# A change to a kernel

A Trainium2 kernel in raw Bass. Each change is traced through the code before it is run; then its result is given, and at the end why.

## The inputs

The reference program's inputs, by name, type and shape:

~~~text
x: float32 [64, 32, 256]
ctx_1024: float32 [64, 257, 256]
mask_BxS2_bf1: bool [64, 257]
L0_xattn_ln_x_g: float32 [256]
L0_xattn_ln_x_b: float32 [256]
L0_xattn_ln_l_g: float32 [256]
L0_xattn_ln_l_b: float32 [256]
L0_xattn_qn_g: float32 [64]
L0_xattn_kn_g: float32 [64]
L0_xattn_Wq: float32 [256, 1024]
L0_xattn_Wkv: float32 [256, 2048]
L0_xattn_Wout: float32 [1024, 256]
L0_xattn_bout: float32 [256]
L0_attn_Wq: float32 [256, 256]
L0_attn_Wk: float32 [256, 256]
L0_attn_Wv: float32 [256, 256]
L0_attn_Wo: float32 [256, 256]
L0_attn_qn_w: float32 [16]
L0_attn_kn_w: float32 [16]
L0_ffn_gate_w: float32 [256, 64]
L0_ffn_shared_gate_w: float32 [256, 1]
L0_ffn_shared_gate_up_w: float32 [256, 1024]
L0_ffn_shared_down_w: float32 [512, 256]
L0_ffn_expert_gate_up_w: float32 [64, 256, 256]
L0_ffn_expert_down_w: float32 [64, 128, 256]
L1_xattn_wq: float32 [256, 16, 64]
L1_xattn_wk: float32 [256, 16, 64]
L1_xattn_wv: float32 [256, 16, 64]
L1_xattn_wo: float32 [16, 64, 256]
L1_xattn_bo: float32 [256]
L1_attn_c_attn_w: float32 [768, 256]
L1_attn_c_attn_b: float32 [768]
L1_attn_q2l_w: float32 [32, 16]
L1_attn_q2l_b: float32 [32]
L1_attn_kv2l_w: float32 [32, 16]
L1_attn_kv2l_b: float32 [32]
L1_attn_l2o_w: float32 [16, 32]
L1_attn_l2o_b: float32 [16]
L1_attn_wqk_w: float32 [32, 32]
L1_attn_wqk_b: float32 [32]
L1_attn_cproj_w: float32 [256, 256]
L1_attn_cproj_b: float32 [256]
L1_ffn_weight: float32 [256, 256]
L1_ffn_aux_weight1: float32 [256, 256]
L1_ffn_aux_weight2: float32 [256, 256]
L1_ffn_bias: float32 [256]
~~~

## The kernel

This version passes the check below. Parts that the changes do not touch are left out, as marked.

~~~python
from collections import namedtuple
from contextlib import ExitStack, contextmanager
import numpy as np
import concourse.bass as bass
from concourse import mybir
F32 = mybir.dt.float32
BF16 = mybir.dt.bfloat16
U32 = mybir.dt.uint32
F32R = mybir.dt.float32r
U8 = mybir.dt.uint8
ALU = mybir.AluOpType
ACT = mybir.ActivationFunctionType
AX = mybir.AxisListType
P = 128
B, S, D = 64, 32, 256
NT = B * S // P
BT = P // S
FC = D // P
# ... lines 19 to 25 left out
NG = B // GB
# ... lines 27 to 38 left out
        self.nc, self.dram, self.used = nc, dram, []
        self.all = ctx.enter_context(nc.psum_tensor("banks", [P, 8, 512], F32))
        self.bank = [self.all[:, 2 * i:2 * i + 2, :] for i in range(4)]
        self.X = ctx.enter_context(nc.sbuf_tensor("residual", [P, NT, D], F32))
        self.ident = ctx.enter_context(nc.sbuf_tensor("ident", [P, P], F32))
# ... lines 44 to 54 left out
    def memory(self):
        with ExitStack() as stack:
            yield stack
# ... lines 58 to 60 left out
    def psum(self, i):
        return self.bank[i // 2][:, i % 2, :]
    def buffers(self, stack, **shapes):
        made = {}
        for name, (shape, dtype) in shapes.items():
            made[name] = stack.enter_context(self.nc.sbuf_tensor(f"{name}_{self.nc.next_id()}", shape, dtype))
        return named(made)
    def sems(self, stage, names):
        return named({n: self.semaphore(f"{stage}_{n}") for n in names.split()})
    def several(self, stage, name, count):
        return [self.semaphore(f"{stage}_{name}{i}") for i in range(count)]
# ... lines 72 to 76 left out
def row_stats(nc, dve, rows, stats, mean_var, stats_done, aggr_done, base=0):
# ... lines 78 to 87 left out
    def __init__(self, kit, stage, stack):
        self.kit, self.nc = kit, kit.nc
        self.m = kit.buffers(stack, stats=([P, 6], F32), pair=([P, 2], F32), mv=([P, NT, 2], F32), rstd=([P, NT], F32))
        self.s = kit.sems(f"{stage}_norm", "stats aggr kept eps rstd passed passed_pool")
# ... lines 92 to 99 left out
    def root(self, pool, first, count, calls):
        pool.wait_ge(self.s.kept, first + count)
        part = slice(first, first + count)
        inv_root(self.nc, pool, self.kit.neg_half[:, 0:count], self.m.rstd[:, part], self.m.mv[:, part, 1], 1.0, LN_EPS, ALU.add, self.s.eps, calls + 1, self.s.rstd)
    def ready(self, dve, count=1):
        dve.wait_ge(self.s.rstd, count)
    def rows(self, out, n, rstd=None):
        rstd = self.m.rstd[:, bass.ds(n, 1)] if rstd is None else rstd
        return self.nc.vector.tensor_scalar(out, self.kit.X[:, n, :], self.m.mv[:, n, 0:1], rstd, ALU.subtract, ALU.mult)
# ... lines 109 to 119 left out
def past(engine, sem, value):
    if not isinstance(value, int) or value > 0:
        engine.wait_ge(sem, value)
# ... lines 123 to 128 left out
        self.kit, self.weights = kit, weights
# ... lines 130 to 149 left out
        for at, rows in ((0, d.lat_hi_b[n]), (S, d.lat_lo_b[n]), (2 * S, d.lat_hi_b[n]), (PARTS * S, d.last_parts[n])):
            engine.dma_start(self.m.tails[at:at + rows.shape[0], j % 2, :].bitcast(F32), rows).then_inc(self.stack_in[j % 2], 16)
def keyed_vector(front, dve):
    kit, nc, m, s, wk = front.kit, front.kit.nc, front.m, front.s, front.weights.mk
# ... lines 154 to 192 left out
    kit, nc, m, s, wk = front.kit, front.kit.nc, front.m, front.s, front.weights.mk
# ... lines 194 to 209 left out
    return named(dict(rstd=rstd, key_norms=key_norms, last_key=last_key))
def keyed_scalar(front, act):
    kit, nc, m, s, wk = front.kit, front.kit.nc, front.m, front.s, front.weights.mk
# ... lines 213 to 238 left out
    kit, nc, m, s, wk = front.kit, front.kit.nc, front.m, front.s, front.weights.mk
# ... lines 240 to 297 left out
    return named(dict(rows_T=rows_T, keys=keys, key_sums=key_sums, sums_T=sums_T, norms_T=norms_T, spread=spread))
def latent_queries(kit, cross, front, ahead):
    nc, d = kit.nc, kit.dram
    X = kit.X
# ... lines 302 to 318 left out
        s = kit.sems("lat", "norm_in w_in wk_in last_in valid_in half set ident16 stats aggr eps r1 r1sq var2 r2 r gain cent ln_ready hi lo lnT_ps lnT k_ps k_sq k_copied kss "
                     "q_ps q_sq q_copied qss rq_scaled rq rk_scaled rk qh kh qT_ps qT_low qT_high kT_ps kT last_cent passed lastn last_hi last3 lastT_ps lastT kl_ps kl_sq "
                     "kl_copied kl_ss rkl_scaled rkl klh klT_ps klT masked mask_out last_out sel_in high split")
        x_in = kit.several("lat", "x_in", XP)
        ln_stored, qT_stored, kT_stored = kit.pair("lat", "ln_stored"), kit.pair("lat", "qT_stored"), kit.pair("lat", "kT_stored")
        def past(engine, sem, value):
            if not isinstance(value, int) or value > 0:
                engine.wait_ge(sem, value)
        with nc.Block(no_gpsimd_drain=True) as block:
# ... lines 328 to 330 left out
                def rows(i):
                    part = slice(i * NT // XP, (i + 1) * NT // XP)
                    sp.dma_start(X[:, part, :], x_tiles[:, part, :]).then_inc(x_in[i], 16)
# ... lines 334 to 613 left out
                def rows_T(n, k):
                    act.wait_ge(s.lnT_ps, n + 1)
                    nc.scalar.copy(m.lnT[:, k].rearrange("p f t -> p (f t)"), kit.psum(0)[:, 0:FC * P]).then_inc(s.lnT, 1)
# ... lines 617 to 643 left out
                def last_rows():
                    act.wait_ge(s.lastn, 1)
                    for i in range(2):
                        nc.scalar.copy(m.last3[:, i, :], m.lastn[:]).then_inc(s.last_hi, 1)
                    act.wait_ge(s.lastT_ps, 1)
                    nc.scalar.copy(m.lastT[:], kit.psum(0)[:, 0:FC * B].rearrange("p (f t) -> p f t", f=FC)).then_inc(s.lastT, 1)
# ... lines 650 to 704 left out
                def rows_T(n, k):
                    pe.wait_ge(s.ln_ready, n + 1)
                    past(pe, s.lnT, n)
                    for f in range(FC):
                        mm = nc.tensor.transpose(kit.psum(0)[:, f * P:(f + 1) * P], m.ln[:, k, f * P:(f + 1) * P], kit.ident[:])
                    mm.then_inc(s.lnT_ps, 1)
                def product(lhsT, rows, bank, w, done):
                    for half in range(2):
                        for f in range(FC):
                            mm = nc.tensor.matmul(kit.psum(bank + half)[0:rows, :], lhsT[:, f, :], w[:, f, half * 512:(half + 1) * 512], start=(f == 0), stop=(f == FC - 1))
                    mm.then_inc(done, 1)
# ... lines 716 to 808 left out
class CrossWeights:
    def __init__(self, kit, stack, stage, keyed):
        self.kit, self.keyed = kit, keyed
        self.m = kit.buffers(stack, wv=([P, FC, INNER], F32), wo=([P, NP_, D], F32), bo=([P, D], F32))
        if keyed:
            self.mk = kit.buffers(stack, wk_hi=([P, FC, INNER], F32R), wk_lo=([P, FC, INNER], F32R), sel=([P, 2, P], BF16),
                                  g_x=([P, D], F32), b_x=([P, D], F32), heads=([P, 2, S], F32))
            self.loaded, self.count = kit.semaphore(f"{stage}_loaded"), 16 * 6
        else:
            self.mp = kit.buffers(stack, wkT=([P, NP_, D], F32))
            self.first, self.first_count = kit.semaphore(f"{stage}_first"), 16 * 2
            self.loaded, self.count = kit.semaphore(f"{stage}_loaded"), 16 * 2
# ... lines 821 to 835 left out
def cross_keyed(kit, stage, weights, front, plain, after):
    nc, d = kit.nc, kit.dram
    X, wm, wk = kit.X, weights.m, weights.mk
    RB, QB, KEYS, ROWS, TAIL, NK = front.RB, front.QB, front.KEYS, front.ROWS, front.TAIL, front.NK
# ... lines 840 to 863 left out
        with nc.Block(no_gpsimd_drain=True) as block:
# ... lines 865 to 1189 left out
def cross_plain(kit, stage, kept, weights, plain, norm, turning, after):
    nc, d = kit.nc, kit.dram
    X, wm, wkT = kit.X, weights.m, weights.mp.wkT
    RB, TB = 4, 4
    HALF = HC // 2
    GN = GT // P
    with kit.memory() as st:
# ... lines 1197 to 1219 left out
        def past(engine, sem, value):
            if value > 0:
                engine.wait_ge(sem, value)
# ... lines 1223 to 1227 left out
        with nc.Block(no_gpsimd_drain=True) as block:
            @block.sync
            def _(sp):
                def rows(n):
                    past(sp, s.diff, n - RB + 1)
                    sp.dma_start(m.rows[:, n % RB], d.ctx[n, 0:KF * P, :].rearrange("(c p) d -> p c d", p=P)).then_inc(rows_in[n % RB], 16)
                    sp.dma_start(m.last[:, n % RB, :], d.ctx[n, KF * P:CTX, :].to_broadcast([P, D])).then_inc(rows_in[n % RB], 16)
                    past(sp, s.mix1, n - TB + 1)
                    sp.dma_start(m.rowsT[:, n % TB], d.ctxT[n].rearrange("(f p) k -> p f k", p=P)).then_inc(rowsT_in[n % TB], 16)
# ... lines 1237 to 1247 left out
            def _(dve):
# ... lines 1249 to 1315 left out
                def last(g):
# ... lines 1317 to 1328 left out
                    if g + 1 < NG:
                        for i in range(GN):
                            after.tile(dve, g * GN + i, s.x_add, g * GN + i + 1)
# ... lines 1332 to 1349 left out
            def _(pool):
# ... lines 1351 to 1360 left out
                def bias(g):
                    for i in range(GN):
                        t = g * GN + i
                        pool.wait_ge(s.xl, t + 1)
                        nc.gpsimd.tensor_tensor(X[:, t, :], X[:, t, :], wm.bo[:], ALU.add).then_inc(s.biased, 1)
# ... lines 1366 to 1377 left out
                def ahead(g, j):
# ... lines 1379 to 1414 left out
            def _(act):
                def rows_T(u, tiles):
                    act.wait_ge(s.xlT_ps, u + 1)
                    nc.scalar.copy(m.xlT[:, :, span(tiles)], kit.psum(6).rearrange("p (f t) -> p f t", f=FC)[:, :, span(tiles)]).then_inc(s.xlT, 1)
# ... lines 1419 to 1434 left out
                def mixed(n, j):
                    for f, done in enumerate((s.mix0, s.mix1)):
                        act.wait_ge(s.mix_ps, n * FC + (f + 1))
                        nc.scalar.activation(m.mix[:, f, :, j * S:(j + 1) * S], kit.bank[3][:, f, :].rearrange("p (h q) -> p h q", h=H), ACT.Identity,
                                             bias=m.rowsT[:, n % TB, f, CTX - 1:CTX]).then_inc(done, 1)
# ... lines 1440 to 1463 left out
                def last(g):
# ... lines 1465 to 1483 left out
            def _(pe):
# ... lines 1485 to 1558 left out
                def project(g):
                    pe.wait_ge(s.mix0, (g + 1) * GB)
                    pe.wait_ge(s.mix1, (g + 1) * GB)
                    for i in range(NP_ // 2):
                        if i >= 2:
                            pe.wait_ge(s.o_dve if i % 2 else s.o_act, g * (NP_ // 4) + i // 2)
                        for pr in (2 * i, 2 * i + 1):
                            for half in range(2):
                                h = 2 * pr + half
                                for f in range(FC):
                                    mm = nc.tensor.matmul(spread[half * DH:(half + 1) * DH, i % 2, (pr % 2) * GT:(pr % 2 + 1) * GT],
                                                          wm.wv[:, f, h * DH:(h + 1) * DH], m.mix[:, f, h, :], start=(f == 0), stop=(f == FC - 1),
                                                          skip_group_check=True)
# ... lines 1572 to 1621 left out
class PlainWeights:
    rotary = False
    def __init__(self, kit, stack, later, queries_in):
        self.kit, self.flat = kit, kit.buffers(later, flat=([P, FC * 4 * D], F32)).flat
        gain = kit.buffers(stack, gain=([P, 2, 2], F32)).gain
        cut = FC * 3 * D
        self.m = named({"w": self.flat[:, 0:cut].rearrange("p (f n) -> p f n", f=FC), "wo": self.flat[:, cut:].rearrange("p (f n) -> p f n", f=FC), "gain": gain})
        self.queries, self.queries_in = self.flat[:].rearrange("p (f n) -> p f n", f=FC), queries_in
        self.zeroed, self.loaded, self.count = kit.semaphore("plain_zeroed"), kit.semaphore("plain_loaded"), 16 * (4 + 4 * BT)
    def zero(self, pool):
        self.kit.nc.gpsimd.memset(self.m.gain[:], 0.0).then_inc(self.zeroed, 1)
    def load(self, engine):
# ... lines 1634 to 1644 left out
class RotaryWeights:
    rotary = True
    def __init__(self, kit, stack):
        self.kit = kit
        self.m = kit.buffers(
            stack, wo=([P, FC, D], F32), bo=([P, D], F32), cos=([P, 16], F32), sin=([P, 2, 16], F32), causal=([P, S], F32), wqk=([P, P], F32), wqkb=([P, 1], F32),
            w=([P, FC, QKV], F32), b=([P, QKV], BF16))
        self.zeroed, self.loaded, self.count = kit.semaphore("rotary_zeroed"), kit.semaphore("rotary_loaded"), 16 * (5 + 8)
# ... lines 1653 to 1655 left out
    def load(self, engine):
# ... lines 1657 to 1664 left out
class RotaryProducts:
    def __init__(self, kit, stack, weights):
        self.kit, self.out = kit, weights
        self.m = kit.buffers(
            stack, cw=([P, 6, D], F32), cb=([P, 6], F32), rep=([P, 2, 32], F32), bd=([P, 2, 8, 32], F32), blk=([P, P], F32),
            kvr=([32, 8, 16], F32), lor=([32, 8, 16], F32), kvb=([32, 1], F32), qlb=([P, 32], F32), klb=([P, 32], F32), lob=([P, 16], F32),
            cbb=([P, 6, P], F32), bdv=([P, P], F32), kvbb=([32, P], F32), b=([P, QKV], F32), rest=([P, QKV], F32), high=([P, QKV], BF16), mid=([P, QKV], BF16))
        self.count = 16 * 11
        self.s = kit.sems("rotary_w", "loaded m2_ps bd bdv cbb out_ps out0 out1 ready high rest mid parts")
    def load(self, engine):
# ... lines 1675 to 1683 left out
        nc, kit, m, s, w = self.kit.nc, self.kit, self.m, self.s, self.out.m.w
# ... lines 1685 to 1696 left out
        nc, kit, s, w = self.kit.nc, self.kit, self.s, self.out.m.w
# ... lines 1698 to 1702 left out
        nc, kit, m, s = self.kit.nc, self.kit, self.m, self.s
# ... lines 1704 to 1710 left out
    def high(self, act):
        nc, m, s, bias = self.kit.nc, self.m, self.s, self.out.m.b
# ... lines 1713 to 1716 left out
    def rest(self, dve):
# ... lines 1718 to 1721 left out
    def mid(self, act):
        nc, m, s, bias = self.kit.nc, self.m, self.s, self.out.m.b
# ... lines 1724 to 1726 left out
    def low(self, dve):
        nc, m, s, bias = self.kit.nc, self.m, self.s, self.out.m.b
# ... lines 1729 to 1732 left out
    def products(self, pe):
        nc, kit, m, s = self.kit.nc, self.kit, self.m, self.s
# ... lines 1735 to 1739 left out
        def rows(c):
            return m.bdv[:] if c >= 4 else m.bd[:, c // 2].rearrange("p a b -> p (a b)")
# ... lines 1742 to 1749 left out
        for c in range(6):
            wide = P if c >= 4 else 256
            out = kit.psum(1 + c // 2)[:, (c % 2) * wide:(c % 2 + 1) * wide]
            mm = nc.tensor.matmul(out, m.cbb[:, c, :], rows(c), start=True, stop=(c < 4))
# ... lines 1754 to 1760 stand in the diff
    LS = S ** -0.5
    EV = D // H
    VB = 5
    QK = 1024 if rotary else 512
    WIDTH, PARTS_Q = (2 * H * S, 1) if rotary else (2 * H * 16, 2)
    GN = GT // P
    with kit.stage() as st:
        m = kit.buffers(
            st, xl=([P, 2, D], F32), xlT=([P, 2, FC, P], F32), qk=([P, 2, WIDTH], F32), v=([P, VB, H, S], F32), qkT=([P, 2, WIDTH], F32), qT=([P, 2, H * S], F32),
            score=([P, H, S], F32), top=([P, H], F32), prob=([P, H, S], F32), mass=([P, H], F32), rmass=([P, H], F32), pT=([P, 2, H, S], F32), yT=([P, FC, P], F32))
        if rotary:
            r = kit.buffers(st, one=([P, P], BF16), causal=([P, HC, S], BF16),
                            lat=([P, 2 * H, S], F32), turn=([P, 2 * H, S], F32), qb=([P, 1], F32))
# ... lines 1774 to 1777 left out
        s = kit.sems(stage, "zero one masked gain qb xl xlT_ps xlT qk_ps v_ps sq raw v ss scaled rss lat cosed turned qk qkT qrT_ps qT s_ps "
# ... lines 1779 to 1784 left out
        def past(engine, sem, value):
            if value > 0:
                engine.wait_ge(sem, value)
        def steps(step):
            for n in range(-6, NT + 1):
                step(n, lambda i: 0 <= n + i < NT)
        with nc.Block(no_gpsimd_drain=True) as block:
# ... lines 1792 to 1797 stand in the diff
                def rows(n):
                    past(dve, s.xlT_ps, n - 1)
                    norm.rows(m.xl[:, n % 2, :], n).then_inc(s.xl, 1)
                def key_sums(n):
                    dve.wait_ge(s.sq, n + 1)
                    past(dve, s.rss, n)
                    nc.vector.tensor_reduce(r.ss[:], r.sq[:].rearrange("p (h e) -> p h e", e=16), AX.X, ALU.add).then_inc(s.ss, 1)
                def cosines(n):
                    past(dve, s.qkT, n - 1)
                    for done, i in ((0, 1), (1, 0)):
                        dve.wait_ge(s.qk_ps, n * 2 + i + 1)
                        if done:
                            dve.wait_ge(s.lat, n * 2 + 1)
                        nc.vector.tensor_tensor(m.qk[:, n % 2, i * H * S:(i + 1) * H * S].rearrange("p (h i e) -> p h i e", h=H, e=2),
                                                kit.psum(2 + i).rearrange("p (h i e) -> p h i e", h=H, e=2),
                                                wm.cos[:].unsqueeze(1).unsqueeze(3).to_broadcast([P, H, 16, 2]), ALU.mult).then_inc(s.cosed, 1)
# ... lines 1814 to 1828 left out
                def shifted(n):
                    dve.wait_ge(s.s_ps, n + 1)
                    nc.vector.tensor_reduce(m.top[:].rearrange("p (a c) -> p a c", a=BT), score, AX.X, ALU.max).then_inc(s.top, 1)
                    dve.wait_ge(s.top, n + 1)
                    past(dve, s.p, n)
                    nc.vector.tensor_tensor(m.score[:].rearrange("p (a c) k -> p a c k", a=BT), score,
                                            m.top[:].rearrange("p (a c) -> p a c", a=BT).unsqueeze(3).to_broadcast([P, BT, HC, S]), ALU.subtract).then_inc(s.shift, 1)
                def softmax(n):
                    dve.wait_ge(s.p, n + 1)
                    nc.vector.tensor_reduce(m.mass[:], m.prob[:], AX.X, ALU.add).then_inc(s.mass, 1)
# ... lines 1839 to 1843 left out
                    past(dve, s.y_ps, n - 1)
                    nc.vector.transpose(m.pT[:, n % 2].rearrange("p h q -> p (h q)"), m.prob[:].rearrange("p h k -> p (h k)")).then_inc(s.pT, 1)
                def add(n):
                    dve.wait_ge(s.o_ps, n + 1)
# ... lines 1848 to 1858 stand in the diff
                        add(n - 1)
                    if has(1):
                        softmax(n + 1)
                    if has(6):
                        if n + 6 == NT - GN:
                            norm.ready(dve, NG)
# ... lines 1865 to 1873 left out
                    if n == -2:
                        for t in range(NT - GN, NT):
                            norm.tile(dve, t)
                def constants():
                    dve.wait_ge(weights.loaded, weights.count)
                    if rotary:
                        nc.vector.tensor_scalar(r.qb[:], wm.wqkb[:], LS, None, ALU.mult).then_inc(s.qb, 1)
                        nc.vector.tensor_copy(r.causal[:], wm.causal[:].unsqueeze(1).to_broadcast([P, HC, S])).then_inc(s.masked, 1)
# ... lines 1882 to 1887 stand in the diff
                    if rotary:
                        pool.wait_ge(s.lat, n * 2 + 2)
                        past(pool, s.qk, n)
                        lat, turn = (x[:].rearrange("p h (i e) -> p h i e", e=2) for x in (r.lat, r.turn))
                        for e in range(2):
                            nc.gpsimd.tensor_tensor(turn[:, :, :, e], lat[:, :, :, 1 - e], wm.sin[:, e, :].unsqueeze(1).to_broadcast([P, 2 * H, 16]), ALU.mult).then_inc(s.turned, 1)
# ... lines 1894 to 1897 left out
                def bias(n):
                    pool.wait_ge(s.xl, n + 1)
                    nc.gpsimd.tensor_tensor(X[:, n, :], X[:, n, :], wm.bo[:], ALU.add).then_inc(s.biased, 1)
                def step(n, has):
                    if rotary and has(2):
                        bias(n + 2)
                    if has(4):
                        inner(n + 4)
                    if n == 0:
# ... lines 1907 to 1912 stand in the diff
                pool.wait_ge(s.xl, 2)
# ... lines 1914 to 1919 stand in the diff
                    act.wait_ge(s.xlT_ps, n + 1)
                    past(act, s.qk_ps, (n - 1) * (2 if rotary else 1))
                    nc.scalar.copy(m.xlT[:, n % 2].rearrange("p f t -> p (f t)"), kit.psum(0)[:, 0:D]).then_inc(s.xlT, 1)
                def inner(n):
                    if rotary:
                        past(act, s.turned, n * 2)
                        for i in range(2):
                            act.wait_ge(s.qk_ps, n * 2 + i + 1)
                            if i == 1:
                                act.wait_ge(s.cosed, n * 2 + 1)
                            nc.scalar.copy(r.lat[:, i * H:(i + 1) * H, :], kit.psum(2 + i).rearrange("p (h l) -> p h l", h=H)).then_inc(s.lat, 1)
# ... lines 1931 to 1945 left out
                def queries(n):
# ... lines 1947 to 1952 left out
                    else:
                        act.wait_ge(s.qkT, n + 1)
                        for half in range(2):
                            nc.scalar.activation(m.qT[:, n % 2, half * D:(half + 1) * D], m.qkT[:, n % 2, 0:D], ACT.Identity, scale=r.gain[:, half:half + 1]).then_inc(s.qT, 1)
# ... lines 1957 to 1960 left out
                def mix_T(n):
                    act.wait_ge(s.y_ps, n + 1)
                    past(act, s.o_ps, n)
                    nc.scalar.copy(m.yT[:].rearrange("p f (b q) -> p b f q", b=BT), mixed).then_inc(s.yT, 1)
                def step(n, has):
                    if not rotary and has(2):
                        queries(n + 2)
                    if has(1):
                        exps(n + 1)
                    if has(5):
# ... lines 1971 to 1976 stand in the diff
                        mix_T(n)
                    if rotary and has(4):
# ... lines 1979 to 1989 stand in the diff
                    pe.wait_ge(s.xl, n + 1)
                    past(pe, s.xlT, n)
                    for f in range(FC):
                        mm = nc.tensor.transpose(kit.psum(0)[:, f * P:(f + 1) * P], m.xl[:, n % 2, f * P:(f + 1) * P], kit.ident[:])
                    mm.then_inc(s.xlT_ps, 1)
                def product(out, n, columns, bias):
                    if rotary:
                        nc.tensor.matmul(out, r.one[:], wm.b[:, columns], start=True, stop=False)
                    for f in range(FC):
                        mm = nc.tensor.matmul(out, m.xlT[:, n % 2, f, :], w[:, f, columns], start=(f == 0 and not rotary), stop=(f == FC - 1))
                    return mm
                def values(n):
                    pe.wait_ge(s.xlT, n + 1)
# ... lines 2003 to 2048 left out
                def mix(n, more):
# ... lines 2050 to 2059 left out
                    mm.then_inc(s.y_ps, 1)
                def output(n):
# ... lines 2062 to 2065 left out
                    for f in range(FC):
                        mm = nc.tensor.matmul(kit.psum(1)[:, 0:D], m.yT[:, f, :], wm.wo[:, f, :], start=(f == 0), stop=(f == FC - 1))
                    mm.then_inc(s.o_ps, 1)
                def step(n, has):
                    if has(1):
                        scores(n + 1)
                    if has(5):
# ... lines 2073 to 2078 stand in the diff
                        values(n + 4)
                    if has(0):
                        mix(n, has(1))
                    if rotary and has(4):
# ... lines 2083 to 2088 stand in the diff
                        extra.second_product(pe)
                if rotary:
# ... lines 2091 to 2096 stand in the diff
        self.m = kit.buffers(stack, wT=([P, FC, D], F32), a1T=([P, FC, D], F32), a2=([P, FC, D], F32), b=([P, D], F32), a12=([P, FC, D], F32), w=([P, FC, D], F32))
        self.loaded, self.count = kit.semaphore("map_loaded"), 64
        self.a12_ps, self.a12, self.w_ps, self.w = (kit.semaphore(f"map_{n}") for n in ("a12_ps", "a12", "w_ps", "w"))
        self.bank = [kit.psum(6), kit.psum(7)]
    def load(self, engine):
        m, d = self.m, self.kit.dram
# ... lines 2103 to 2105 left out
    def product(self, lhsT, rhs, bank, done):
        for i in range(FC):
            for f in range(FC):
                mm = self.kit.nc.tensor.matmul(bank[:, i * D:(i + 1) * D], lhsT[:, f, i * P:(i + 1) * P], rhs[:, f, :], start=(f == 0), stop=(f == FC - 1))
        mm.then_inc(done, 1)
    def first_product(self, pe):
        pe.wait_ge(self.loaded, self.count)
        self.product(self.m.a1T, self.m.a2, self.bank[0], self.a12_ps)
    def second_product(self, pe):
        pe.wait_ge(self.a12, 1)
        self.product(self.m.wT, self.m.a12, self.bank[1], self.w_ps)
    def first_copy(self, act):
        act.wait_ge(self.a12_ps, 1)
        self.kit.nc.scalar.copy(self.m.a12[:], self.bank[0].rearrange("p (f n) -> p f n", f=FC)).then_inc(self.a12, 1)
# ... lines 2120 to 2201 stand in the diff
GS = 512
EB, OB = 7, 8
class MixtureWeights:
    def __init__(self, kit, stack):
        self.kit = kit
        self.m = kit.buffers(stack, wg=([P, FC, E_ + 1], F32), sgu=([P, FC, 2 * IS], F32), sd=([P, IS // P, D], F32), before=([P, P], F32),
                             rank=([P, NT], F32), first=([P, E_], F32), anti=([P, P], F32))
        self.loaded, self.count = kit.semaphore("moe_loaded"), 112
    def load(self, engine):
        m, d = self.m, self.kit.dram
# ... lines 2212 to 2215 left out
class ExpertWeights:
    def __init__(self, kit, stack):
        self.kit = kit
        m = kit.buffers(stack, wgu=([P, E_ // 2, FC, 2 * I_], F32), wd=([I_, E_ // 2, D], F32))
        self.wgu, self.wd = m
        self.loaded, self.count = kit.semaphore("experts_early"), 2 * 16 * (E_ // 2)
# ... lines 2222 to 2225 left out
class RoutedRows:
    def __init__(self, kit, stack):
        self.kit = kit
        self.m = kit.buffers(stack, flat=([P, EB * ROUTED], F32))
        self.rows = self.m.flat[:].rearrange("p (b c) -> p b c", b=EB)
        self.rows_in = kit.several("exp", "rows_in", EB)
# ... lines 2232 to 2240 left out
def route(kit, weights, norm, kept, early, routed):
    nc, d = kit.nc, kit.dram
    X = kit.X
    GN, GT_, ROUNDS = NT // 4, 4, CAP // 8
    HALF = GN // 2
    SN, RT = IS // P, 8
    RING = {use: i for i, use in enumerate(
        [("rows", 0, 0), ("rows", 0, 1), ("rows", 1, 0), ("rows", 1, 1), ("rows", 2, 0), ("rows", 2, 1), ("keys", 0), ("rows", 3, 0), ("rows", 3, 1), ("keys", 1), ("keys", 2), ("keys", 3)])}
    with kit.stage() as st:
        wm = weights.m
        m = kit.buffers(
            st, ones=([P, P], BF16), before=([P, P], BF16), xlT=([P, FC, B * S], F32), logit=([P, NT, E_ + 1], F32), best=([P, NT, TOPK], F32),
            rest=([P, GT_, E_], F32), chosen=([P, NT, E_], BF16), keep=([P, GT_, E_], F32), place=([P, GT_, E_], F32), far=([P, E_], F32), spot=([P, GT_, TOPK], F32),
# ... lines 2254 to 2257 left out
        stored = kit.several("moe", "stored", RT)
        share = m.logit[:, :, 0:E_]
        rows_ = routed.m.flat[:, 0:RT * D].rearrange("p (t d) -> p t d", t=RT)
        with nc.Block(no_gpsimd_drain=True) as block:
            @block.sync
            def _(sp):
# ... lines 2264 to 2274 left out
            def _(dve):
                def group(g):
                    return slice(GT_ * g, GT_ * g + GT_)
                def rows(first, count):
                    if first >= RT:
                        dve.wait_ge(s.ring_ps, RING["rows", (first + count - RT) // GT_ - 1, 1] + 1)
                    for n in range(first, first + count):
                        if n >= RT:
                            dve.wait_ge(stored[n % RT], 16 * (n // RT))
                        norm.rows(rows_[:, n % RT, :], n).then_inc(s.xl, 1)
# ... lines 2285 to 2337 left out
                norm.tile(dve, NT - 1)
# ... lines 2339 to 2401 left out
            def _(pool):
# ... lines 2403 to 2419 left out
            def _(act):
                def rows_T(g, half):
                    use, n = RING["rows", g, half], GT_ * g + 2 * half
                    act.wait_ge(s.ring_ps, use + 1)
                    nc.scalar.copy(m.xlT[:, :, n * P:(n + 2) * P], kit.psum(use % 2).rearrange("p (f t) -> p f t", f=FC)).then_inc(s.ring, 1)
# ... lines 2425 to 2467 left out
            def _(pe):
# ... lines 2469 to 2579 left out
def experts(kit, kept, weights, routed, plain):
    nc, d = kit.nc, kit.dram
    TURN = E_ // 2
    with kit.memory() as st:
        m = kit.buffers(
            st, rowsT=([P, 2, FC, CAP], F32), silu=([I_, 2, CAP], F32), hidT=([I_, 2, CAP], F32),
            out=([CAP, OB, D], F32), zero=([2, D], F32))
        s = kit.sems("exp", "zero zero_out rT_ps rT gu_ps silu hid y_ps out")
        rows, rows_in, stored = routed.rows, routed.rows_in, kit.several("exp", "stored", OB)
# ... lines 2589 to 2591 left out
        with nc.Block(no_gpsimd_drain=True) as block:
            @block.sync
            def _(sp):
# ... lines 2595 to 2608 left out
            def _(pool):
                for e in range(EB, E_):
                    pool.wait_ge(s.out, e - EB + 1)
                    routed.fetch(kept, e)
            @block.vector
            def _(dve):
# ... lines 2615 to 2631 left out
            def _(act):
                def rows_T(e):
                    act.wait_ge(s.rT_ps, e + 1)
                    if e >= 2:
                        act.wait_ge(s.gu_ps, e - 1)
                    nc.scalar.copy(m.rowsT[:, e % 2].rearrange("p f t -> p (f t)"), kit.psum(e % 2)[:, 0:FC * CAP]).then_inc(s.rT, 1)
# ... lines 2638 to 2651 left out
            def _(pe):
                def rows_T(e):
                    pe.wait_ge(rows_in[e % EB], 16 * (e // EB + 1))
                    if e >= 2:
                        pe.wait_ge(s.rT, e - 1)
                    for f in range(FC):
                        mm = nc.tensor.transpose(kit.psum(e % 2)[:, f * CAP:(f + 1) * CAP], rows[:, e % EB, f * P:(f + 1) * P], kit.ident[:])
                    mm.then_inc(s.rT_ps, 1)
# ... lines 2660 to 2686 left out
def build(nc, dram):
    d = dram
    with ExitStack() as ctx:
        kit = Kit(nc, ctx, dram)
        with kit.stage() as outer:
            norms = named({stage: Norm(kit, stage, outer) for stage in ("sa0", "moe", "lq1", "sa1", "map")})
            queries_in = kit.semaphore("queries_in")
            kept = kit.buffers(outer, token=([CAP, E_], U32), address=([P, NT, TOPK], U32))
            with kit.stage() as st:
                plain = PlainWeights(kit, st, outer, queries_in)
                with kit.stage() as inner:
# ... lines 2698 to 2700 left out
                    latent_queries(kit, cross, front, lambda engine: cross.load(engine, d.Wkv[:, INNER:2 * INNER], d.Wout, d.bout))
                    cross_keyed(kit, "xa0", cross, front, plain, norms.sa0)
                mix = MixtureWeights(kit, st)
                self_attention(kit, "sa0", plain, norms.sa0, mix.load, None, norms.moe)
                mixture(kit, kept, mix, norms.moe, plain)
            with kit.stage() as st:
                turning = RotaryWeights(kit, st)
# ... lines 2708 to 2716 stand in the diff
    a = {k: np.asarray(v) for k, v in inputs.items()}
    x0, s0, f0, x1, s1, f1 = (f"L{i}_{n}_" for i in range(2) for n in ("xattn", "attn", "ffn"))
    row = np.arange(P)
    freq = np.outer(row % S, 1.0 / 10000.0 ** (np.arange(0, 32, 2, dtype=np.float32) / np.float32(32))).astype(np.float32)
    constants = {
        "ident": np.eye(P), "sel": (row[:, None, None] % DH < 24) & (row[:, None, None] % 8 == BT * np.arange(2)[None, :, None] + row[None, None, :] // S),
        "heads": np.arange(S)[None, None, :] == 2 * np.arange(2)[None, :, None] + row[:, None, None] // DH,
        "cos": np.cos(freq), "sin": np.stack([-np.sin(freq), np.sin(freq)], 1),
# ... lines 2725 to 2749 left out
    handles["out_tiles"] = out.rearrange("(t p) d -> t p d", p=P)
    for i in ("hi", "lo"):
        lat = nc.dram_tensor(f"scratch_lat_{i}", (B * S, D), F32, kind="Internal").ap()
# ... lines 2753 to 2758 left out
    handles["routed"] = nc.dram_tensor("scratch_routed", (B * S, ROUTED), F32, kind="Internal").ap()
# ... lines 2760 to 2765 left out
~~~

## The check

Each version is built for the chip and then run in the instruction-level simulator with its race detector on. The run must end, and the outputs must be finite and agree with the reference within bounds. A version can fail by a data race, a semaphore race, a deadlock, NaN or inf, wrong values, a read of memory that it has not written, or a refusal by the build. The simulator fills memory that was never written with NaN and refuses most reads of bytes that still belong to an earlier tile.

## Change 1, to the kernel above

~~~diff
--- before.py
+++ after.py
@@ -1754,7 +1754,7 @@
             if c >= 4:
                 mm = nc.tensor.matmul(out, m.kvbb[:], m.lor[:].rearrange("p a b -> p (a b)"), start=False, stop=True)
         mm.then_inc(s.out_ps, 1)
-def self_attention(kit, stage, weights, norm, ahead, extra, after):
+def self_attention(kit, stage, weights, norm, ahead, extra, after, last=None):
     nc = kit.nc
     X = kit.X
     rotary, wm = weights.rotary, weights.m
@@ -1792,6 +1792,8 @@
             @block.sync
             def _(sp):
                 ahead(sp)
+                if last is not None:
+                    last.store(sp)
             @block.vector
             def _(dve):
                 norm.ready(dve, NG - 1)
@@ -1848,11 +1850,13 @@
                     if rotary:
                         dve.wait_ge(s.biased, n + 1)
                     nc.vector.tensor_tensor(X[:, n, :], X[:, n, :], kit.psum(1)[:, 0:D], ALU.add).then_inc(s.x_add, 1)
-                    if n + 1 < NT:
+                    if n + 1 < NT or last is not None:
                         after.tile(dve, n, s.x_add, n + 1)
                 def step(n, has):
                     if n == -4:
                         constants()
+                    if last is not None and n == NT:
+                        last.last_rows(dve, NT - 2)
                     if has(1):
                         shifted(n + 1)
                     if has(-1):
@@ -1882,6 +1886,10 @@
                     else:
                         nc.vector.scalar_tensor_tensor(r.gain[:], wm.gain[:, 0], 16 ** -0.5, wm.gain[:, 1], ALU.mult, ALU.mult).then_inc(s.gain, 1)
                 steps(step)
+                if last is not None:
+                    last.last_rows(dve, NT - 1)
+                    last.last_total(dve, last.last - 2)
+                    last.last_total(dve, last.last - 1)
             @block.gpsimd
             def _(pool):
                 def inner(n):
@@ -1907,6 +1915,16 @@
                         norm.root(pool, NT - GN, GN, NG - 1)
                     if has(-2) and n % GN == 1:
                         after.root(pool, n - 3, GN, (n - 3) // GN)
+                        if last is not None:
+                            last.rows(pool, n - 3)
+                            last.rows(pool, n - 2)
+                    if last is not None:
+                        if n == 1:
+                            last.bias(pool)
+                        if n == NT:
+                            after.root(pool, NT - 2, 1, NG - 1)
+                        if NT - 4 < n < NT:
+                            last.total(pool, n - NT + 3)
                 if rotary:
                     nc.gpsimd.memset(r.one[:], 1.0).then_inc(s.one, 1)
                     pool.wait_ge(weights.loaded, weights.count)
@@ -1914,6 +1932,12 @@
                 nc.gpsimd.memset(m.v[:, 0], 0.0).then_inc(s.zero, 1)
                 nc.gpsimd.memset(m.v[:, 1:VB], 0.0).then_inc(s.zero, 1)
                 steps(step)
+                if last is not None:
+                    last.total(pool, 3)
+                    last.total(pool, 4)
+                    after.root(pool, NT - 1, 1, NG)
+                    last.total(pool, 5)
+                    last.total(pool, 6)
             @block.scalar
             def _(act):
                 def rows_T(n):
@@ -1971,6 +1995,11 @@
                         rows_T(n + 5)
                     if rotary and has(2):
                         queries(n + 2)
+                    if last is not None and NT - 5 < n < NT:
+                        last.copy(act, n - NT + 5)
+                    if last is not None and n == NT - 1:
+                        last.tanh(act, 3)
+                        last.copy(act, 5)
                     if not rotary and has(4):
                         values(n + 4)
                     if has(0):
@@ -1979,11 +2008,23 @@
                         values(n + 4)
                     if has(4):
                         inner(n + 4)
+                    if last is not None and n == NT - 5:
+                        last.copy(act, 0)
+                    if last is not None and NT - 5 < n < NT:
+                        last.tanh(act, n - NT + 4 if n < NT - 1 else 4)
                     if extra is not None and n == -4:
                         extra.first_copy(act)
                     if extra is not None and n == -3:
                         extra.second_copy(act)
                 steps(step)
+                if last is not None:
+                    last.copy(act, 6)
+                    last.tanh(act, 5)
+                    last.copy(act, 7)
+                    last.tanh(act, 6)
+                    last.copy(act, 8)
+                    last.tanh(act, 7)
+                    last.tanh(act, 8)
             @block.tensor
             def _(pe):
                 def rows_T(n):
@@ -2073,6 +2114,11 @@
                         rows_T(n + 5)
                     if has(-1):
                         output(n - 1)
+                    if last is not None and NT - 5 < n < NT:
+                        last.rows_T(pe, n - NT + 5)
+                    if last is not None and n == NT - 1:
+                        last.product(pe, r.one[:], 3)
+                        last.rows_T(pe, 5)
                     if rotary and has(2):
                         latent_T(n + 2, has(3))
                     if not rotary and has(4):
@@ -2083,6 +2129,16 @@
                         values(n + 4)
                     if has(4):
                         project(n + 4)
+                    if last is not None and n == NT - 5:
+                        pe.wait_ge(s.xlT, NT)
+                        last.rows_T(pe, 0)
+                    if last is not None and NT - 5 < n < NT:
+                        if n == NT - 4:
+                            pe.wait_ge(s.cosed, 2 * NT)
+                            pe.wait_ge(s.lat, 2 * NT)
+                        if n == NT - 2:
+                            pe.wait_ge(s.qT, NT)
+                        last.product(pe, r.one[:], n - NT + 4 if n < NT - 1 else 4)
                     if extra is not None and n == -4:
                         extra.first_product(pe)
                     if extra is not None and n == -3:
@@ -2091,6 +2147,14 @@
                     pe.wait_ge(s.one, 1)
                 pe.wait_ge(weights.loaded, weights.count)
                 steps(step)
+                if last is not None:
+                    last.rows_T(pe, 6)
+                    last.product(pe, r.one[:], 5)
+                    last.rows_T(pe, 7)
+                    last.product(pe, r.one[:], 6)
+                    last.rows_T(pe, 8)
+                    last.product(pe, r.one[:], 7)
+                    last.product(pe, r.one[:], 8)
 class MapWeights:
     def __init__(self, kit, stack):
         self.kit = kit
@@ -2120,82 +2184,103 @@
     def second_copy(self, act):
         act.wait_ge(self.w_ps, 1)
         self.kit.nc.scalar.copy(self.m.w[:], self.bank[1].rearrange("p (f n) -> p f n", f=FC)).then_inc(self.w, 1)
-def tanh_map(kit, weights, norm):
-    nc, d = kit.nc, kit.dram
-    X = kit.X
-    TB, AHEAD = 4, 3
-    with kit.memory() as st:
-        wm = weights.m
-        m = kit.buffers(st, xl=([P, TB, D], F32), xlT=([P, TB, FC, P], F32), h=([P, TB, D], F32), y=([P, TB, D], F32), out=([P, TB, D], F32))
-        s = kit.sems("map", "xl xlT_ps xlT h_ps h y out")
-        stored = kit.several("map", "stored", TB)
-        def past(engine, sem, value):
-            if value > 0:
-                engine.wait_ge(sem, value)
-        with nc.Block(no_gpsimd_drain=True) as block:
-            @block.sync
-            def _(sp):
-                for n in range(NT):
-                    sp.wait_ge(s.out, n + 1)
-                    sp.dma_start(d.out_tiles[n], m.out[:, n % TB, :]).then_inc(stored[n % TB], 16)
-                for k in range(TB):
-                    sp.wait_ge(stored[k], 16 * (NT // TB))
-            @block.vector
-            def _(dve):
-                def rows(n):
-                    past(dve, s.xlT_ps, n - TB + 1)
-                    norm.rows(m.xl[:, n % TB, :], n).then_inc(s.xl, 1)
-                norm.ready(dve, NG - 1)
-                for n in range(TB):
-                    rows(n)
-                norm.tile(dve, NT - 1)
-                for n in range(NT):
-                    dve.wait_ge(s.h_ps, n + 1)
-                    past(dve, s.y, n - TB + 1)
-                    nc.vector.tensor_tensor(m.h[:, n % TB, :], kit.psum(4 + n % TB)[:, 0:D], wm.b[:], ALU.add).then_inc(s.h, 1)
-                    if n + TB == NT - 2:
-                        norm.ready(dve, NG)
-                    if n + TB < NT:
-                        rows(n + TB)
-            @block.gpsimd
-            def _(pool):
-                norm.root(pool, NT - 2, 2, NG - 1)
-                for n in range(NT):
-                    pool.wait_ge(s.y, n + 1)
-                    past(pool, stored[n % TB], 16 * (n // TB))
-                    nc.gpsimd.tensor_tensor(m.out[:, n % TB, :], X[:, n, :], m.y[:, n % TB, :], ALU.add).then_inc(s.out, 1)
-            @block.scalar
-            def _(act):
-                def rows_T(n):
-                    act.wait_ge(s.xlT_ps, n + 1)
-                    past(act, s.h_ps, n - TB + 1)
-                    nc.scalar.copy(m.xlT[:, n % TB].rearrange("p f t -> p (f t)"), kit.psum(n % TB)[:, 0:D]).then_inc(s.xlT, 1)
-                for n in range(AHEAD):
-                    rows_T(n)
-                for n in range(NT):
-                    if n + AHEAD < NT:
-                        rows_T(n + AHEAD)
-                    act.wait_ge(s.h, n + 1)
-                    past(act, s.out, n - TB + 1)
-                    nc.scalar.activation(m.y[:, n % TB, :], m.h[:, n % TB, :], ACT.Tanh).then_inc(s.y, 1)
-            @block.tensor
-            def _(pe):
-                def rows_T(n):
-                    pe.wait_ge(s.xl, n + 1)
-                    past(pe, s.xlT, n - TB + 1)
-                    for f in range(FC):
-                        mm = nc.tensor.transpose(kit.psum(n % TB)[:, f * P:(f + 1) * P], m.xl[:, n % TB, f * P:(f + 1) * P], kit.ident[:])
-                    mm.then_inc(s.xlT_ps, 1)
-                for n in range(AHEAD):
-                    rows_T(n)
-                for n in range(NT):
-                    pe.wait_ge(s.xlT, n + 1)
-                    past(pe, s.h, n - TB + 1)
-                    for f in range(FC):
-                        mm = nc.tensor.matmul(kit.psum(4 + n % TB)[:, 0:D], m.xlT[:, n % TB, f, :], wm.w[:, f, :], start=(f == 0), stop=(f == FC - 1))
-                    mm.then_inc(s.h_ps, 1)
-                    if n + AHEAD < NT:
-                        rows_T(n + AHEAD)
+class TanhMap:
+    UNITS = [(2 * u, 2) for u in range(NT // 2 - 1)] + [(NT - 2, 1), (NT - 1, 1)]
+    def __init__(self, kit, stack, weights, norm):
+        self.kit, self.weights, self.norm = kit, weights, norm
+        self.m = kit.buffers(
+            stack, xl=([P, NT, D], F32), xlT=([P, NT, FC, P], F32), y=([P, NT, D], F32), out=([P, NT, D], F32),
+            b=([P, 2 * D], BF16), high=([P, D], BF16), rest=([P, D], F32), mid=([P, D], BF16))
+        self.s = kit.sems("map", "b xl xl14 xl15 xlT_ps xlT y_ps y out out_dve stored")
+        self.last = len(self.UNITS)
+    def bank(self, u):
+        return self.kit.psum(3 if u < 2 else 2 + u % 2)
+    def bias(self, pool):
+        nc, m, s, w = self.kit.nc, self.m, self.s, self.weights
+        half = [slice(0, D), slice(D, 2 * D)]
+        pool.wait_ge(w.loaded, w.count)
+        nc.gpsimd.memset(m.b[:], 0.0).then_inc(s.b, 1)
+        pool.wait_ge(s.b, 1)
+        nc.gpsimd.tensor_copy(m.high[:], w.m.b[:]).then_inc(s.b, 1)
+        pool.wait_ge(s.b, 2)
+        nc.gpsimd.tensor_copy(m.b[0:1, half[0]], w.m.b[0:1, :]).then_inc(s.b, 1)
+        pool.wait_ge(s.b, 3)
+        nc.gpsimd.tensor_copy(m.b[0:1, half[1]], w.m.b[0:1, :]).then_inc(s.b, 1)
+        pool.wait_ge(s.b, 4)
+        nc.gpsimd.tensor_tensor(m.rest[:], w.m.b[:], m.high[:], ALU.subtract).then_inc(s.b, 1)
+        pool.wait_ge(s.b, 5)
+        nc.gpsimd.tensor_copy(m.b[32:33, half[0]], m.rest[32:33, :]).then_inc(s.b, 1)
+        pool.wait_ge(s.b, 6)
+        nc.gpsimd.tensor_copy(m.b[32:33, half[1]], m.rest[32:33, :]).then_inc(s.b, 1)
+        pool.wait_ge(s.b, 7)
+        nc.gpsimd.tensor_copy(m.mid[:], m.rest[:]).then_inc(s.b, 1)
+        pool.wait_ge(s.b, 8)
+        nc.gpsimd.tensor_tensor(m.b[64:65, half[0]], m.rest[64:65, :], m.mid[64:65, :], ALU.subtract).then_inc(s.b, 1)
+        pool.wait_ge(s.b, 9)
+        nc.gpsimd.tensor_tensor(m.b[64:65, half[1]], m.rest[64:65, :], m.mid[64:65, :], ALU.subtract).then_inc(s.b, 1)
+        pool.wait_ge(s.b, 10)
+    def rows(self, pool, n):
+        m, norm = self.m, self.norm
+        norm.ready(pool, n // 2 + 1)
+        self.kit.nc.gpsimd.tensor_scalar(m.xl[:, n, :], self.kit.X[:, n, :], norm.m.mv[:, n, 0:1], norm.m.rstd[:, n:n + 1], ALU.subtract, ALU.mult).then_inc(self.s.xl, 1)
+    def last_rows(self, dve, n):
+        self.norm.ready(dve, n - NT // 2 + 2)
+        self.norm.rows(self.m.xl[:, n, :], n).then_inc(self.s.xl14 if n == NT - 2 else self.s.xl15, 1)
+    def rows_T(self, pe, u):
+        m, s, (t, count) = self.m, self.s, self.UNITS[u]
+        if t == NT - 2:
+            pe.wait_ge(s.xl14, 1)
+        elif t == NT - 1:
+            pe.wait_ge(s.xl15, 1)
+        else:
+            pe.wait_ge(s.xl, t + 2)
+        if u > 0:
+            pe.wait_ge(s.xlT, u)
+        for i in range(count):
+            for f in range(FC):
+                mm = self.kit.nc.tensor.transpose(self.kit.psum(0)[:, i * D + f * P:i * D + (f + 1) * P], m.xl[:, t + i, f * P:(f + 1) * P], self.kit.ident[:])
+        mm.then_inc(s.xlT_ps, 1)
+    def copy(self, act, u):
+        m, s, (t, count) = self.m, self.s, self.UNITS[u]
+        act.wait_ge(s.xlT_ps, u + 1)
+        self.kit.nc.scalar.copy(m.xlT[:, t:t + count].rearrange("p t f x -> p (t f x)"), self.kit.psum(0)[:, 0:count * D]).then_inc(s.xlT, 1)
+    def product(self, pe, one, u):
+        nc, m, s, w, (t, count) = self.kit.nc, self.m, self.s, self.weights, self.UNITS[u]
+        pe.wait_ge(s.xlT, u + 1)
+        if u == 0:
+            pe.wait_ge(s.b, 10)
+            pe.wait_ge(w.w, 1)
+        if u == 1:
+            pe.wait_ge(s.y, 1)
+        if u > 2:
+            pe.wait_ge(s.y, u - 1)
+        nc.tensor.matmul(self.bank(u)[:, 0:count * D], one, m.b[:, 0:count * D], start=True, stop=False, skip_group_check=True)
+        for i in range(count):
+            for f in range(FC):
+                mm = nc.tensor.matmul(self.bank(u)[:, i * D:(i + 1) * D], m.xlT[:, t + i, f, :], w.m.w[:, f, :], start=False, stop=(f == FC - 1), skip_group_check=True)
+        mm.then_inc(s.y_ps, 1)
+    def tanh(self, act, u):
+        m, s, (t, count) = self.m, self.s, self.UNITS[u]
+        act.wait_ge(s.y_ps, u + 1)
+        self.kit.nc.scalar.activation(m.y[:, t:t + count, :].rearrange("p t n -> p (t n)"), self.bank(u)[:, 0:count * D], ACT.Tanh).then_inc(s.y, 1)
+    def total(self, pool, u):
+        m, s, (t, count) = self.m, self.s, self.UNITS[u]
+        pool.wait_ge(s.y, u + 1)
+        self.kit.nc.gpsimd.tensor_tensor(m.out[:, t:t + count, :], self.kit.X[:, t:t + count, :], m.y[:, t:t + count, :], ALU.add).then_inc(s.out, 1)
+    def last_total(self, dve, u):
+        m, s, (t, count) = self.m, self.s, self.UNITS[u]
+        dve.wait_ge(s.y, u + 1)
+        self.kit.nc.vector.tensor_tensor(m.out[:, t, :], self.kit.X[:, t, :], m.y[:, t, :], ALU.add).then_inc(s.out_dve, 1)
+    def store(self, sp):
+        m, s = self.m, self.s
+        for u, (t, count) in enumerate(self.UNITS):
+            if count == 2:
+                sp.wait_ge(s.out, u + 1)
+            else:
+                sp.wait_ge(s.out_dve, t - NT + 3)
+            for i in range(count):
+                sp.dma_start(self.kit.dram.out_tiles[t + i], m.out[:, t + i, :]).then_inc(s.stored, 16)
+        sp.wait_ge(s.stored, 16 * NT)
 E_, TOPK, CAP = 64, 8, 128
 I_, IS = 128, 512
 ROUTED = D + E_
@@ -2708,9 +2793,8 @@
                 with kit.stage() as inner:
                     cross = CrossWeights(kit, inner, "xa1", False)
                     cross_plain(kit, "xa1", kept, cross, plain, norms.lq1, turning, norms.sa1)
-                last = MapWeights(kit, st)
-                self_attention(kit, "sa1", turning, norms.sa1, last.load, last, norms.map)
-                tanh_map(kit, last, norms.map)
+                mapped = MapWeights(kit, st)
+                self_attention(kit, "sa1", turning, norms.sa1, mapped.load, mapped, norms.map, TanhMap(kit, st, mapped, norms.map))
 def kernel(**inputs):
     import concourse.bacc as bacc
     from concourse.bass_utils import run_bass_kernel_spmd
~~~

### Trace

1. The hunks in order.
- `self_attention` gains `last=None`.
- SP: `last.store(sp)` after `ahead(sp)`.
- DVE: `after.tile` also for tile 15; `last_rows(dve, 14)` at n = 16; after the steps, `last_rows(15)`, `last_total(7)`, `last_total(8)`.
- Pool: `rows` after each `after.root`; `bias` at n = 1; one-tile roots for 14 and 15; `total(0..6)`.
- ACT: `copy` and `tanh` for units 0 to 8, from psum(0) and from psum(2)/psum(3).
- PE: `rows_T` into psum(0), `product` into psum(2)/psum(3).
- `tanh_map` goes; `TanhMap` holds xl, xlT, y, out, b, high, rest, mid and eleven semaphores.
- `build` passes `TanhMap(kit, st, mapped, norms.map)`.

2. Sizes. NT = 16, and `NT // 2 - 1` = 7, so UNITS is (0,2), (2,2) … (12,2), (14,1), (15,1): units 0 to 8 and `last` = 9. The removed `norm.root(pool, NT - 2, 2, NG - 1)` followed roots of GN tiles, giving GN = 2, NG = 8. `last_total(dve, last.last - 2)` is unit 7, t = 14; the other is unit 8, t = 15. Consistent.

3. Norm counts. `has(-2) and n % GN == 1` gives n = 3, 5 … 15, roots of tiles 0-1 … 12-13 with calls 0 … 6. At n = 16 `after.root(pool, NT - 2, 1, NG - 1)` has calls 7, then `NG` is 8. `s.rstd` therefore runs 1 … 9. `rows(pool, n)` waits `n // 2 + 1`: 1 for tile 0, 7 for tile 12. `last_rows` waits `n - NT // 2 + 2`: 8 and 9. Each matches its root. The kept waits are 15 and 16, and tile 15 is now kept because `or last is not None` admits n = 15. For sa0 `last` is None, so `route` still does its own `norm.tile(dve, NT - 1)`.

4. Does Pool read its own results too early? The Trainium skill's GPSIMD page warns that consecutive Pool instructions do not synchronise the cores. `norm.ready(pool, …)` waits on rstd before the `tensor_scalar`; X and mv come through kept, which follows the DVE's x_add wait. In `bias`, each of the ten operations increments `s.b` and is followed by a wait: 1 memset, 2 high, 3-4 row 0, 5 rest, 6-7 row 32, 8 mid, 9-10 row 64. Operands start at partitions 0, 32 and 64. `w.loaded` orders the DMA. Closed.

5. Bias value. `m.b` is zero except row 0 = bf16(b), row 32 = bf16(rest), row 64 = rest - mid. `r.one` is all ones, so the first matmul writes high + mid + low in every row. The old code used `wm.b[:]` as a full [P, D] addend, so rows 32 and 64 hold the same bias. PE waits `s.one` before the steps, and `s.b` 10 and `w.w` 1 at unit 0.

6. PSUM accumulation. `product` opens with `start=True` over 0:count*D, at most 512 fp32 columns: one bank. The following matmuls use `start=False` on those same columns, so they add. Both tiles share the one opening clear; neither clears the other. Closed by `start=False` in the inner loop.

7. Bank 0. PE at n = 11 waits `s.xlT` 16: all sixteen attention copies out of psum(0) have completed, and rows_T(15) was issued at n = 10. Afterwards `rows_T(u)` waits xlT ≥ u, the previous copy. The new transposes also use columns 256:512, which attention's `[:, 0:D]` did not. Whether `values` or the mix uses those columns stands in lines left out; no printed line gives such a user.

8. Banks 2 and 3. Units use 3, 3, 2, 3, 2, 3, 2, 3, 2. Product(0) at n = 12 waits cosed 32 and lat 32; each tile increments both twice, so all qk reads are over, and project(15) was issued at n = 11. Product(1) waits y 1. Product(2) at n = 14 waits qT 16 before bank 2; latent_T(15) was issued at n = 13. Product(3) waits y 2, so tanh(1) has left bank 3; product(4) waits y 3, so tanh(2) has left bank 2; unit 8 waits y 7, after tanh(6). Where `latent_T` writes is left out, but the explicit qT wait fits bank 2. No collision follows from printed lines.

9. Deadlock at n = 11 to 14. PE 11 issues rows_T(0), needing xl 2 (Pool n = 3); ACT 11 copies it. PE 12: rows_T(1), needing xlT 1 from ACT 11, then product(0). ACT 12: copy(1), tanh(0). PE 13 and ACT 13 do units 2 and 1 alike. PE 14: rows_T(3), product(2). ACT 14: copy(3), tanh(2). At n = 12 ACT's queries(14) precedes copy(1) while PE's rows_T(1) precedes latent_T(14); PE needs only copy(0), from the step before, so no cycle.

10. n = 15. PE: rows_T(4), product(3), rows_T(5), mix(15), product(4). ACT: copy(4), tanh(3), copy(5), mix_T(15), tanh(4). The orders agree. rows_T(5) needs xl 12, from Pool n = 13, which needs kept 12 from DVE n = 12. Pool's total(0), (1), (2) at n = 13, 14, 15 need y 1, 2, 3, from ACT 12, 13, 14.

11. The tail. DVE n = 16 begins with last_rows(14), waiting for rstd 8. Pool's root(14) needs kept 15, given by add(14) at DVE n = 15, so placing it before add(15) is safe. Pool's total(3), total(4) need y 5, from ACT 15; then root(15) needs kept 16 from add(15). That needs output(15), on PE at n = 16 after product(4), which needs only y 3 and xlT 5. DVE then gets rstd 9. PE: rows_T(6), product(5), rows_T(7), product(6), rows_T(8), product(7), product(8). ACT: copy(6), tanh(5), copy(7), tanh(6), copy(8), tanh(7), tanh(8). rows_T(8) needs xlT 8 from copy(7), and copy(8) follows tanh(6), whose product precedes rows_T(8). No circle.

12. Stores. Units 0-6 wait out 1 … 7, incremented by Pool alone in order. Units 7, 8 wait `t - NT + 3` = 1, 2 on out_dve. The shared `s.stored` has one wait, 16 * 16 = 256, the full total; the partial-count hazard the Trainium skill's DMA page describes does not arise. xl, xlT, y and out are indexed by tile and never reused, so the removed ring waits have nothing left to guard.

13. Layout and space. Transposes go to column i*D + f*P; xlT flattened as (t f x) gives the same order. Growth is four 16 KiB buffers plus 3 KiB. With X 16, flat 8, rotary weights about 16, map weights 11 and attention about 52, the visible sum is near 172 KiB, under 208; the rest of `Kit` is left out. GpSimd touches no PSUM; its operands are SBUF tensors and [P, 1] scalars.

14. No printed line yields a fault. The riskiest new access is product(0) into bank 3 while attention still runs; `pe.wait_ge(s.cosed, 2 * NT)` and `pe.wait_ge(s.lat, 2 * NT)` close it. Remaining doubt is the unseen users of banks 0, 2 and 3. The forecast is a pass.

Verdict before the run: it passes the check (chance of passing: 79 in 100).

### Result

The version passed the check. It also gave the right result on a Trainium2 chip.

## Why change 1 passed

A near version failed with a data race:

~~~text
RaceCondition: Serialization hazard (Pool instruction with Q7 core 0 reading SBUF partitions 32-47 then Pool instruction with Q7 core 2 reading SBUF partitions 32-47): the earlier instruction is Pool instruction #1583 and engine Pool is only synchronized with Pool instructions through #1581 when the current instruction issues; two Q7 cores both reading, or both writing, the same 16 SBUF partitions at the same time can corrupt data and hang the Pool engine (seen on trn2 hardware). Make the Pool engine wait for the earlier instruction's completion before it issues the current one.
Earlier instruction:
[cut]
~~~

From that version to this one:

~~~diff
--- before.py
+++ after.py
@@ -2198,18 +2198,26 @@
     def bias(self, pool):
         nc, m, s, w = self.kit.nc, self.m, self.s, self.weights
+        half = [slice(0, D), slice(D, 2 * D)]
         pool.wait_ge(w.loaded, w.count)
         nc.gpsimd.memset(m.b[:], 0.0).then_inc(s.b, 1)
+        pool.wait_ge(s.b, 1)
         nc.gpsimd.tensor_copy(m.high[:], w.m.b[:]).then_inc(s.b, 1)
         pool.wait_ge(s.b, 2)
-        for i in range(2):
-            nc.gpsimd.tensor_copy(m.b[0:1, i * D:(i + 1) * D], w.m.b[0:1, :]).then_inc(s.b, 1)
+        nc.gpsimd.tensor_copy(m.b[0:1, half[0]], w.m.b[0:1, :]).then_inc(s.b, 1)
+        pool.wait_ge(s.b, 3)
+        nc.gpsimd.tensor_copy(m.b[0:1, half[1]], w.m.b[0:1, :]).then_inc(s.b, 1)
+        pool.wait_ge(s.b, 4)
         nc.gpsimd.tensor_tensor(m.rest[:], w.m.b[:], m.high[:], ALU.subtract).then_inc(s.b, 1)
         pool.wait_ge(s.b, 5)
-        for i in range(2):
-            nc.gpsimd.tensor_copy(m.b[32:33, i * D:(i + 1) * D], m.rest[32:33, :]).then_inc(s.b, 1)
+        nc.gpsimd.tensor_copy(m.b[32:33, half[0]], m.rest[32:33, :]).then_inc(s.b, 1)
+        pool.wait_ge(s.b, 6)
+        nc.gpsimd.tensor_copy(m.b[32:33, half[1]], m.rest[32:33, :]).then_inc(s.b, 1)
+        pool.wait_ge(s.b, 7)
         nc.gpsimd.tensor_copy(m.mid[:], m.rest[:]).then_inc(s.b, 1)
         pool.wait_ge(s.b, 8)
-        for i in range(2):
-            nc.gpsimd.tensor_tensor(m.b[64:65, i * D:(i + 1) * D], m.rest[64:65, :], m.mid[64:65, :], ALU.subtract).then_inc(s.b, 1)
+        nc.gpsimd.tensor_tensor(m.b[64:65, half[0]], m.rest[64:65, :], m.mid[64:65, :], ALU.subtract).then_inc(s.b, 1)
+        pool.wait_ge(s.b, 9)
+        nc.gpsimd.tensor_tensor(m.b[64:65, half[1]], m.rest[64:65, :], m.mid[64:65, :], ALU.subtract).then_inc(s.b, 1)
+        pool.wait_ge(s.b, 10)
     def rows(self, pool, n):
         m, norm = self.m, self.norm
~~~

The place most easily broken is `bias(pool)`. Its operands start at partition 0, then 32, then 64, and the cores of a Pool compute instruction count from the operand's start. A copy reading `m.rest[32:33, :]` puts core 0 on partitions 32-47. The full copy `nc.gpsimd.tensor_copy(m.mid[:], m.rest[:])` puts core 2 there.

The message states the deciding rule: two Q7 cores must not both read, or both write, the same 16 partitions at once. The GPSIMD page adds that consecutive Pool instructions are no barrier between cores.

The near version waited for `s.b` 5, issued both row-32 copies, then issued the `m.mid` copy with no wait. The printed part of the message does not name the pair, but in the lines that differ only a row-32 copy followed by the `m.mid` copy fits its cores and partitions. #1583 is then likely the second row-32 copy, and #1581 the `m.rest` subtraction, whose completion the wait for 5 awaits.

Here `pool.wait_ge(s.b, 7)` stands between them. `pool.wait_ge(s.b, 10)` does the same after the row-64 subtractions, before Pool's next full-height work; the near version lacked that wait, but its stop came earlier. The older kernel has no `bias` of this kind in its map stage. The chip run also gave the right result.

The trace in hindsight. Step 4 decided it: ten increments, each followed by a wait, with operands starting at 0, 32 and 64. It argued only that Pool might read its own results too early; it did not name two cores reading the same partitions, although the waits it listed close that too. Step 14 put the greatest risk on bank 3 instead. Steps 7, 8 and 13 rested partly on left-out lines: the users of banks 0 and 2, and the rest of `Kit`. The pass settles those doubts for the simulated run, and the build settles the space.

To carry over. When added GpSimd instructions use operands that start at different partitions, check for a completion wait between each neighbouring pair that touches the same 16 partitions, even when both only read them.
